# A change to a kernel

A Trainium2 kernel in Tile. Each change is traced through the code before it is run; then its result is given, and at the end why.

## The inputs

From the reference program:

~~~python
kernel_name = 'mk_xattn_ffn_d2_seqx_r4_1a9d7b'
~~~

The reference program's inputs, by name, type and shape:

~~~text
x: float32 [4, 512, 512]
ctx_1024: float32 [4, 512, 256]
L0_xattn_in_proj_w: float32 [512, 256]
L0_xattn_conv_w: float32 [512, 4]
L0_xattn_conv_b: float32 [512]
L0_xattn_x_proj_w: float32 [48, 512]
L0_xattn_dt_proj_w: float32 [512, 16]
L0_xattn_dt_proj_b: float32 [512]
L0_xattn_A_log: float32 [512, 16]
L0_xattn_D: float32 [512]
L0_ffn_gate_weight: float32 [64, 512]
L0_ffn_gate_up_proj: float32 [64, 384, 512]
L0_ffn_down_proj: float32 [64, 512, 192]
L0_ffn_similarity: float32 [64, 64]
L1_xattn_Wq: float32 [512, 2048]
L1_xattn_Wk: float32 [256, 2048]
L1_xattn_Wv: float32 [256, 2048]
L1_xattn_Wo: float32 [2048, 512]
L1_xattn_gq: float32 [128]
L1_xattn_gk: float32 [128]
L1_ffn_w1: float32 [2048, 512]
L1_ffn_w2: float32 [512, 2048]
~~~

## The kernel

This version passes the check below. Parts that the changes do not touch are left out, as marked.

~~~python
from contextlib import ExitStack
import concourse.bass as bass
import concourse.tile as tile
from concourse import mybir
from concourse._compat import with_exitstack
from concourse.masks import make_identity
F32 = mybir.dt.float32
F16 = mybir.dt.float16
BF16 = mybir.dt.bfloat16
I16 = mybir.dt.int16
I32 = mybir.dt.int32
U32 = mybir.dt.uint32
# ... lines 13 to 17 left out
P = 128
B, S, DM = 4, 512, 512
NT = B * S // P
NC = DM // P
CTX = 256
EPS = 1e-5
DS, DC, DR = 16, 4, 16
NG = 4
E, TOPK, SEL, FI = 64, 8, 4, 192
THRESH = 0.5
FL = FI - P
FIRST, THREE = ((96, 4), (64, 16), (32, 42)), 42
ROOM = [2 * P + next((m for m, end in FIRST if i < end), 0) for i in range(E)]
BASE = [2 * i + min(i, THREE) for i in range(E + 1)]
ROWS = [sum(ROOM[:i]) for i in range(E + 1)]
NB = BASE[E]
# ... lines 34 to 39 stand in the diff
class Common:
    def __init__(self, tc, pool):
        nc = tc.nc
        self.tc, self.nc = tc, nc
        self.ident = pool.tile([P, P], F32, name="ident")
        make_identity(nc, self.ident)
        self.ones = pool.tile([P, P], F32, name="ones")
        nc.vector.memset(self.ones, 1.0)
def rsqrt(nc, pool, out, v, tag):
    shape = list(out.shape)
    r = pool.tile(shape, F32, name=f"rs_r_{tag}", tag=f"rs_r_{tag}")
    t = pool.tile(shape, F32, name=f"rs_t_{tag}", tag=f"rs_t_{tag}")
# ... lines 52 to 57 left out
def layernorm_stats(nc, pool, xs, tag):
    n = len(xs)
    mv = pool.tile([P, n, 2], F32, name=f"mv_{tag}", tag=f"mv_{tag}")
    for i, x in enumerate(xs):
        st = pool.tile([P, 6], F32, name=f"st_{tag}", tag=f"st_{tag}")
# ... lines 63 to 65 left out
    nc.vector.tensor_scalar(ve, mv[:, :, 1], EPS, None, ALU.add)
# ... lines 67 to 69 left out
class Plan:
    def __init__(self):
        self.steps = []
    def at(self, time, f, *a):
        self.steps.append((time, len(self.steps), f, a))
    def run(self):
        for *_, f, a in sorted(self.steps, key=lambda x: x[:2]):
            f(*a)
class Gate:
    W = E + SEL
    def __init__(self, cm, x_all, w, dr, const, work, row, psum):
        self.cm, self.x_all, self.dr = cm, x_all, dr
        self.work, self.row, self.psum = work, row, psum
        nc = self.nc = cm.nc
        self.gwT = const.tile([P, NC, E], F32, name="gwT")
        nc.sync.dma_start(self.gwT, w["gate_wT"].rearrange("(c p) e -> p c e", p=P))
        self.four = const.tile([P, TOPK], F32, name="four")
        nc.vector.memset(self.four, 2.0)
        self.half = const.tile([P, 1], F32, name="ghalf")
        nc.vector.memset(self.half, -0.5)
        self.s = {}
    def stats(self, t):
        nc = self.nc
        sts = self.work.tile([P, 6], F32, name="g_st")
        nc.vector.bn_stats(sts, self.x_all[:, t, :])
# ... lines 95 to 97 left out
        nc.gpsimd.tensor_scalar(ve, mv[:, 1:2], EPS, None, ALU.add)
# ... lines 99 to 101 left out
    def norm(self, t):
        nc = self.nc
        mv, rstd = self.s[t]
        xn = self.s[t] = self.row("xn")
        nc.vector.tensor_scalar(xn, self.x_all[:, t, :], mv[:, 0:1], rstd, ALU.subtract, ALU.mult)
        nc.sync.dma_start(self.dr["xn"][t * P:(t + 1) * P, :], xn)
    def turn(self, t):
        xn = self.s[t]
        pt = self.s[t] = self.psum([P, NC, P], "g_pt", t)
        for c in range(NC):
            self.nc.tensor.transpose(pt[:, c, :], xn[:, c * P:(c + 1) * P], self.cm.ident)
    def logits(self, t):
        nc = self.nc
        xT = self.row("xT").rearrange("p (c t) -> p c t", c=NC)
        nc.scalar.copy(xT, self.s[t])
        pl = self.s[t] = self.psum([P, E], "g_pl", t)
        for c in range(NC):
            nc.tensor.matmul(pl, xT[:, c, :], self.gwT[:, c, :], start=c == 0, stop=c == NC - 1)
    def exps(self, t):
# ... lines 121 to 124 left out
        z = self.s[t] = self.work.tile([P, 3, self.W], F32, name="g_z")
        nc.gpsimd.memset(z[:, 0, E:], 2.0)
        nc.scalar.activation(z[:, 0, 0:E], pl, AF.Exp, bias=nmx)
    def top(self, t):
        nc = self.nc
        z = self.s.pop(t)
        top = self.work.tile([P, TOPK], F32, name="g_top")
        nc.vector.max(top, z[:, 0, 0:E])
        nc.vector.match_replace(z[:, 1, 0:E], top, z[:, 0, 0:E], -1.0)
        nc.vector.tensor_copy(self.four[:, 0:SEL], top[:, 0:SEL])
        nc.vector.match_replace(z[:, 2, :], self.four, z[:, 0, :], -1.0)
        nc.gpsimd.memset(z[:, 1, E:], 0.0)
        nc.sync.dma_start(self.dr["z"][t], z)
        return z
    STEPS = "stats", "norm", "turn", "logits", "exps", "top"
@with_exitstack
def ssm_phase(ctx, cm, x_all, w, kv, dr):
    tc, nc = cm.tc, cm.nc
    pool = {n: ctx.enter_context(tc.tile_pool(name=f"a_p{n}", bufs=n)) for n in (1, 2, 3, 4, 5, 6)}
    cp = ctx.enter_context(tc.tile_pool(name="a_const", bufs=1))
    small = ctx.enter_context(tc.tile_pool(name="a_small", bufs=2))
    dp = ctx.enter_context(tc.tile_pool(name="a_dram", bufs=1, space=DRAM))
    ps = ctx.enter_context(tc.tile_pool(name="a_ps", bufs=1, space=PSUM))
    py = ctx.enter_context(tc.tile_pool(name="a_py", bufs=1, space=PSUM))
    pda = ctx.enter_context(tc.tile_pool(name="a_pda", bufs=2, space=PSUM))
    KC = CTX // P
    NP = DS // 2
    R = 64
    def load_x(b):
        nc.sync.dma_start(x_all[:, b * NC:(b + 1) * NC, :],
                          w["x"][b * S:(b + 1) * S, :].rearrange("(c p) d -> p c d", p=P))
    winT = pool[4].tile([P, KC, DM], F32, name="winT", tag="bb")
    nc.sync.dma_start(winT, w["in_proj_wT"].rearrange("(k p) e -> p k e", p=P))
    vecs = {}
    for n, shape in (("conv_w", [P, NC, DC]), ("conv_b", [P, NC]), ("D", [P, NC])):
        t = vecs[n] = cp.tile(shape, F32, name=f"v_{n}")
# ... lines 161 to 165 left out
    for at, rows_ in ((slice(0, DR), slice(0, DR)), (slice(R // 2, R), slice(DR, DR + 2 * DS))):
        nc.scalar.dma_start(xpT[:, :, at],
                            w["x_proj_wT"][:, rows_].rearrange("(c p) k -> p c k", p=P))
    dtT = cp.tile([DR + 1, DM], F32, name="dtT")
# ... lines 170 to 175 left out
    bc_dram = dp.tile([B, R // 2, S], F32, name="bc_dram")
    wcv_dram = dp.tile([P, KC, DC, DM], F32, name="wcv_dram")
    st = {}
    def load_ctx(b, again=False):
        t = pool[2].tile([P, KC, S + DC - 1], F32, name="ctxb")
        nc.vector.memset(t[:, :, 0:DC - 1], 0.0)
        nc.sync.dma_start(t[:, :, DC - 1:],
                          w["ctxT"][:, b * S:(b + 1) * S].rearrange("(k p) s -> p k s", p=P))
# ... lines 184 to 186 left out
        st[b] = dict(ctx=t, w=[], u=[], gz=[], delta=[], du=[], bb=[], cb=[],
                     mv=small.tile([P, NC, 2], F32, name="mv"))
    def load_wcv(b, c):
        t = pool[2].tile([P, KC, DC, P], F32, name="wcvc")
        nc.sync.dma_start(t, wcv_dram[:, :, :, c * P:(c + 1) * P])
        st[b]["w"].append(t)
    def conv(b, c, parts):
        s = st[b]
        if 0 in parts:
            s["pin"] = ps.tile([P, S], F32, name="pin")
        for i in parts:
            k, j = divmod(i, DC)
            nc.tensor.matmul(s["pin"], s["w"][c][:, k, j, :], s["ctx"][:, k, j:j + S], start=i == 0,
                             stop=i == KC * DC - 1)
    def take_conv(b, c):
        u = pool[6].tile([P, S], F32, name="u")
        nc.scalar.activation(u, st[b]["pin"], AF.Identity, bias=vecs["conv_b"][:, c:c + 1])
        st[b]["u"].append(u)
    def conv_0(c):
        s = st[0]
        pin = (ps if c % 2 else py).tile([P, S], F32, name="pin0", tag="pa" if c % 2 else "yT")
        for k in range(KC):
            nc.tensor.matmul(pin, winT[:, k, c * P:(c + 1) * P], s["ctx"][:, k, DC - 1:],
                             start=k == 0, stop=k == KC - 1)
        xin = pool[2].tile([P, S + DC - 1], F32, name="xin", tag="wcvc")
        nc.gpsimd.memset(xin[:, 0:DC - 1], 0.0)
        nc.scalar.copy(xin[:, DC - 1:], pin)
        u = pool[6].tile([P, S], F32, name="u")
        nc.vector.tensor_scalar(u, xin[:, DC - 1:], vecs["conv_w"][:, c, DC - 1:],
                                vecs["conv_b"][:, c:c + 1], ALU.mult, ALU.add)
        for j in range(DC - 1):
# ... lines 218 to 221 left out
    def fold():
        cw = pool[4].tile([P, DC, DM], F32, name="cw", tag="cb")
        nc.sync.dma_start(cw, w["conv_wT"].unsqueeze(0).to_broadcast([P, DC, DM]))
        for k, tag in enumerate(("bb", "cb")):
            t = pool[4].tile([P, DC, DM], F32, name=f"wcv{k}", tag=tag)
            nc.gpsimd.tensor_tensor(t, winT[:, k:k + 1, :].to_broadcast([P, DC, DM]), cw,
# ... lines 228 to 232 left out
    def stats(b, c):
        sts = small.tile([P, 6], F32, name="st_a")
        nc.vector.bn_stats(sts, x_all[:, b * NC + c, :])
        nc.vector.bn_aggr(st[b]["mv"][:, c, :], sts)
    def norm(b):
        s = st[b]
        ve = small.tile([P, NC], F32, name="ve_a")
        nc.gpsimd.tensor_scalar(ve, s["mv"][:, :, 1], EPS, None, ALU.add)
        s["rstd"] = small.tile([P, NC], F32, name="rstd_a")
        nc.gpsimd.tensor_tensor(s["rstd"], ve, half, ALU.pow)
        s["nmr"] = small.tile([P, NC], F32, name="nmr")
        nc.gpsimd.tensor_tensor(s["nmr"], s["mv"][:, :, 0], s["rstd"], ALU.mult)
        nc.gpsimd.tensor_scalar(s["nmr"], s["nmr"], -1.0, None, ALU.mult)
    def silu_gz(b):
        s = st[b]
        for c in range(NC):
            gz = pool[5].tile([P, S], F32, name="gz")
            nc.scalar.activation(gz, x_all[:, b * NC + c, :], AF.Silu, bias=s["nmr"][:, c:c + 1],
                                 scale=s["rstd"][:, c:c + 1])
            s["gz"].append(gz)
    def project(b):
        pd = st[b]["pd"] = ps.tile([R, S], F32, name="pd", tag="pa")
        for c in range(NC):
            nc.tensor.matmul(pd, xpT[:, c, :], st[b]["u"][c], start=c == 0, stop=c == NC - 1)
    def take_project(b):
        xd = st[b]["xd"] = pool[1].tile([R, S], F32, name="xd")
        nc.scalar.activation(xd, st[b]["pd"], AF.Identity, bias=cm.ident[0:R, DR:DR + 1])
        nc.sync.dma_start(bc_dram[b], xd[R // 2:, :])
    def rows(b, g):
        for name, row in (("bb", g * NG), ("cb", DS + g * NG)):
            t = pool[4].tile([P, NG, S], F32, name=name, tag=name)
            nc.sync.dma_start(
                t, bc_dram[b, row:row + NG, :].unsqueeze(0).to_broadcast([P, NG, S]))
            st[b][name].append(t)
    def steps_a(b, c):
        s = st[b]
        pdt = s["pdt"] = ps.tile([P, S], F32, name="pdt", tag="pa")
        nc.tensor.matmul(pdt, dtT[:, c * P:(c + 1) * P], s["xd"][0:DR + 1, :], start=True,
                         stop=True)
        e, wt = (pool[1].tile([P, S], F32, name=n) for n in ("e", "wt"))
        s["e"], s["wt"] = e, wt
        nc.scalar.activation(e, pdt, AF.Abs)
        nc.scalar.activation(e, e, AF.Exp, scale=-1.0)
        nc.scalar.activation(wt, e, AF.Identity, bias=cm.ones[:, 0:1])
    def steps_ln(b):
        s = st[b]
        s["ln"] = (pool[5].tile([P, S], F32, name="ln", tag="gz") if b == 0 else
                   ps.tile([P, S], F32, name="ln", tag="pin"))
        nc.scalar.activation(s["ln"], s["wt"], AF.Ln)
    def steps_b(b, c):
        s = st[b]
        e, wt, ln = s["e"], s["wt"], s["ln"]
        nc.vector.scalar_tensor_tensor(e, wt, 1.0, e, ALU.subtract, ALU.subtract)
# ... lines 286 to 293 left out
    VT = H // HG * (S // P)
    pvs, wvs = {}, {}
    def load_wv(n):
        g = n // (S // P) % (H // HG)
        cols = slice(g * HG * HD, (g + 1) * HG * HD)
        wvs[n // (S // P)] = t = pool[2].tile([P, KC, HG * HD], F32, name="Wv")
        nc.sync.dma_start(t, w["Wv"][:, cols].rearrange("(k p) e -> p k e", p=P))
    def values(b, n, Wv):
        g, kc = divmod(n, S // P)
        pv = pvs[b, n] = ps.tile([P, HG * HD], F32, name="pv")
        at = slice(DC - 1 + kc * P, DC - 1 + (kc + 1) * P)
        for k in range(KC):
            nc.tensor.matmul(pv, st[b]["ctx"][:, k, at], Wv[:, k, :], start=k == 0,
# ... lines 307 to 313 stand in the diff
    dBus, dAs, hcs, yTs = {}, {}, {}, {}
    def inputs(q):
        if q < len(seq):
            b, c, i = seq[q]
            j = i % 2 * 2
            dBus[q] = pool[3].tile([P, 2, S], F32, name="dBu")
            nc.gpsimd.tensor_tensor(dBus[q], st[b]["bb"][i // 2][:, j:j + 2, :],
                                    st[b]["du"][c].unsqueeze(1).to_broadcast([P, 2, S]), ALU.mult)
    def decays(q):
        if q < len(seq):
            b, c, i = seq[q]
            dAs[q] = pda.tile([P, 2, S], F32, name="dA")
            for j in range(2):
                n = 2 * i + j
                nc.scalar.activation(dAs[q][:, j, :], st[b]["delta"][c], AF.Exp,
                                     scale=negA[:, c, n:n + 1])
    def scan(q):
# ... lines 331 to 334 left out
        dA, dBu = dAs.pop(q), dBus.pop(q)
# ... lines 336 to 340 left out
    def turn_onto(yT, t, first, last):
        for lc in range(NC):
            nc.tensor.matmul(yT[:, lc, :], t[:, lc * P:(lc + 1) * P], cm.ident,
                             is_transpose=True, start=first and lc == 0, stop=last,
                             skip_group_check=True)
    def sums(q):
# ... lines 347 to 351 left out
        hc = hcs.pop(q)
# ... lines 353 to 356 left out
    def direct(b, c):
        st[b]["Du"] = pool[1].tile([P, S], F32, name="Du")
        nc.scalar.activation(st[b]["Du"], st[b]["u"][c], AF.Copy, scale=vecs["D"][:, c:c + 1])
    def gate(b, c):
        s = st[b]
        pg = ps.tile([P, NC, P], F32, name="pgz", tag="pa")
        for lc in range(NC):
            nc.tensor.transpose(pg[:, lc, :], s["gz"][c][:, lc * P:(lc + 1) * P], cm.ident)
        s["pgz"] = pg
    def take_gate(b, c):
        s = st[b]
        s["gzT"] = pool[1].tile([P, NC, P], F32, name="gzT")
        nc.scalar.copy(s["gzT"], s["pgz"])
    def result(b, c):
        t = pool[1].tile([P, NC, P], F32, name="yg")
        nc.vector.tensor_tensor(t, yTs.pop((b, c)), st[b]["gzT"], ALU.mult)
        xv = x_all[:, b * NC:(b + 1) * NC, c * P:(c + 1) * P]
        nc.gpsimd.tensor_tensor(xv, xv, t, ALU.add)
    def ahead(b, s):
# ... lines 376 to 390 left out
        if s in (22, 24, 26, 28):
            steps_b(b, (s - 22) // 2)
        if s in (20, 22, 24, 26):
            steps_a(b, (s - 20) // 2)
        if s in (21, 23, 25, 27):
            steps_ln(b)
        if s == 28:
            silu_gz(b)
        if s == 20 and b + 1 < B:
            start(b + 1)
        if s == 20 and b + 1 == B:
# ... lines 402 to 416 stand in the diff
        load_wcv(b, 1)
    load_ctx(0)
    load_x(0)
    for c in range(NC):
        conv_0(c)
    fold()
    project(0)
    take_project(0)
    for g in range(DS // NG):
        rows(0, g)
    for b in range(1, B):
        load_x(b)
    for c in range(NC):
        stats(0, c)
    norm(0)
    steps_a(0, 0)
    steps_ln(0)
    steps_b(0, 0)
    decays(0)
    inputs(0)
    inputs(1)
    start(1)
    load_wv(0)
# ... lines 440 to 445 stand in the diff
        scan(q)
        if i == 3:
            direct(b, c)
        if q == 0:
            silu_gz(0)
        if q in (4, 6, 13):
            steps_b(0, len(st[0]["du"]))
        if q in (2, 4, 11):
            steps_a(0, len(st[0]["du"]))
        if q in (3, 5, 12):
            steps_ln(0)
        late = 6 if c == NC - 1 or q < NP else 1
        if i == late + 1:
            take_gate(b, c)
        if b + 1 < B:
# ... lines 461 to 468 stand in the diff
            values((b + 1) % B, q % SL // 2, wvs[q // 8])
# ... lines 470 to 476 stand in the diff
@with_exitstack
def moe_phase(ctx, cm, x_all, w, kv, dr, out):
    tc, nc = cm.tc, cm.nc
    keep = ctx.enter_context(tc.tile_pool(name="b_keep", bufs=1))
    dp = ctx.enter_context(tc.tile_pool(name="b_dram", bufs=1, space=DRAM))
    y_dram = dp.tile([ROWS[E], DM], F32, name="y_dram")
    z_dram = dp.tile([NOV * P, DM], F32, name="z_dram")
    r = dict(wk=keep.tile([P, NT, TOPK], F32, name="wk"),
             pos=keep.tile([P, NT, TOPK], I32, name="pos"),
             tok=keep.tile([P, 3, E], I32, name="tok"),
             widx=keep.tile([P, E], I32, name="widx"),
# ... lines 488 to 491 left out
    with ExitStack() as es:
        more = es.enter_context(tc.tile_pool(name="b_more", bufs=1))
        with tc.manual_schedule():
            route(cm, x_all, w, kv, dr, r, more)
        experts(cm, w, kv, dr, y_dram, r, tern, more)
        many = nc.values_load(r["many"][0:1, 0:1], min_val=0, max_val=NOV)
        with tc.If(many > 0):
            rest(cm, x_all, w, dr["xn"], z_dram, r, many)
    with tc.manual_schedule():
        attend(cm, x_all, w, kv, y_dram, r["wk"], r["pos"], tern, out)
@with_exitstack
def combine(ctx, cm, x_all, y_dram, wk, pos):
    gp = ctx.enter_context(cm.tc.tile_pool(name="b_comb", bufs=8))
    for t in range(NT):
        for k in range(TOPK):
            combine_slot(cm, gp, x_all, y_dram, wk, pos, t, k)
def combine_slot(cm, pool, x_all, y_dram, wk, pos, t, k):
    nc = cm.nc
    yg = gather(nc, pool, "yg", DM, y_dram[:, :], pos[:, t, k:k + 1])
    nc.vector.scalar_tensor_tensor(x_all[:, t, :], yg, wk[:, t, k:k + 1], x_all[:, t, :],
                                   ALU.mult, ALU.add)
@with_exitstack
def route(ctx, cm, x_all, w, kv, dr, r, more):
    tc, nc = cm.tc, cm.nc
    cp = ctx.enter_context(tc.tile_pool(name="r_const", bufs=1))
    p2 = ctx.enter_context(tc.tile_pool(name="r_p2", bufs=2))
    ps = ctx.enter_context(tc.tile_pool(name="r_ps", bufs=1, space=PSUM))
    pt2 = ctx.enter_context(tc.tile_pool(name="r_pt", bufs=2, space=PSUM))
    vec, gp, act, pe = nc.vector, nc.gpsimd, nc.scalar, nc.tensor
    plan = Plan()
    LOW, SL = 11, TOPK
    HALF = NT // 2
    c = {}
    def small_psum(shape, dtype=F32):
        return ps.tile(shape, dtype, name="psmall")
    def consts():
        def iota(shape, name, pattern, base=0, mult=0, dtype=I32, pool=cp):
            t = pool.tile(shape, dtype, name=name)
            gp.iota(t, pattern=pattern, base=base, channel_multiplier=mult)
            return t
        def cast(t, name, dtype=F32):
            f = cp.tile(list(t.shape), dtype, name=name)
            act.copy(f, t)
# ... lines 535 to 538 left out
        c["col"] = iota([P, 3, E, SL], "col", [[1, 3], [16, E], [0, SL]], dtype=I16)
        c["lin"] = iota([P, P, SL], "lin", [[1, P], [0, SL]], dtype=I16)
        c["bias"] = cast(iota([1, HALF, E], "bias_i", [[0, HALF], [1 << LOW, E]]), "bias", BF16)
        c["ones"] = cp.tile([P, P], F16, name="ones16")
        vec.memset(c["ones"], 1.0)
        c["onesb"] = cp.tile([1, P], BF16, name="onesb")
        vec.memset(c["onesb"], 1.0)
        c["ident"] = cast(cm.ident, "ident16", F16)
        before = cp.tile([P, P], F32, name="before")
        gp.affine_select(out=before, in_=cm.ones, pattern=[[1, P]], compare_op=ALU.is_gt, fill=0.0,
                         base=0, channel_multiplier=-1)
        c["before"] = cast(before, "before16", F16)
        gp.affine_select(out=sim, in_=sim, pattern=[[1, E]], compare_op=ALU.not_equal, fill=1.0,
# ... lines 552 to 583 stand in the diff
            vec.tensor_tensor(d, c["prow"][:, a * E:(a + 1) * E], cm.ident[0:E, 0:E], ALU.mult)
            s = cp.tile([E, 1], F32, name=name)
            vec.tensor_reduce(s, d, AX.X, ALU.add)
            return s
        all_c, prim_c = col(0, "all_c"), col(1, "prim_c")
        pm = cp.tile([E, E], F32, name="pm")
        vec.tensor_scalar(pm, c["prow"][:, E:], 0.5, None, ALU.is_ge)
        cand = cp.tile([E, E], F32, name="cand")
        vec.tensor_tensor(cand, sim, pm, ALU.mult)
        vec.tensor_scalar(pm, pm, 1.0, 3e38, ALU.subtract, ALU.mult)
        vec.tensor_tensor(cand, cand, pm, ALU.add)
        best = cp.tile([E, 8], F32, name="best")
# ... lines 596 to 605 left out
        vec.tensor_scalar(mapc, prim_c, 0.5, None, ALU.is_lt)
# ... lines 607 to 616 left out
    def remap(h):
        pm = ps.tile([P, HALF, E], F32, name=f"pc{h}", tag=f"big{h}")
        for t in range(h * HALF, (h + 1) * HALF):
            pe.matmul(pm[:, t % HALF, :], mT[:, t, :], c["map"], start=True, stop=True)
        vec.tensor_scalar(chosen[:, h * HALF:(h + 1) * HALF, :], pm, 1.0, None, ALU.min)
    def ranks(h):
        pr = c["rank", h] = ps.tile([P, HALF, E], F32, name=f"pr{h}", tag=f"big{h}")
        f = "p t e -> p (t e)"
        ch = chosen[:, h * HALF:(h + 1) * HALF, :]
        pe.matmul(pr.rearrange(f), c["onesb"], c["bias"].rearrange(f), start=True, stop=False,
# ... lines 627 to 629 left out
        for t in range((h + 1) * HALF - 1):
            n = min(HALF, (h + 1) * HALF - 1 - t)
            pe.matmul(pr[:, HALF - n:, :], c["ones"], bmid(chosen[:, t, :], n), start=False,
                      stop=t == (h + 1) * HALF - 2, skip_group_check=True)
    codes = r["codes"] = more.tile([P, NT, E], F32, name="codes")
    top = r["top"] = more.tile([P, NT, TOPK], F32, name="slot_codes")
    def code(h):
        at = slice(h * HALF, (h + 1) * HALF)
        vec.scalar_tensor_tensor(codes[:, at, :], c["rank", h], 1.0, chosen[:, at, :], ALU.add,
                                 ALU.mult)
        for t in range(h * HALF, (h + 1) * HALF):
            vec.max(top[:, t, :], codes[:, t, :])
    col = cp.tile([P, NT, TOPK], I16, name="slot_col")
    lin = cp.tile([P, NT, TOPK], I16, name="slot_lin")
    def decode(h):
        at = slice(h * HALF, (h + 1) * HALF)
        v = p2.tile([P, HALF, TOPK], I32, name="v")
        vec.tensor_scalar(v, top[:, at, :], -1.0, None, ALU.add)
        for out, op, by in ((col, ALU.arith_shift_right, 7), (lin, ALU.bitwise_and, P - 1)):
            t = p2.tile([P, HALF, TOPK], I32, name="v2")
            vec.tensor_scalar(t, v, by, None, op)
            vec.tensor_copy(out[:, at, :], t)
    def onehots(t):
        ol = p2.tile([P, P, SL], F16, name="ol")
        vec.tensor_tensor(ol, bmid(lin[:, t, :], P), c["lin"], ALU.is_equal)
        ob = p2.tile([P, 3 * E, SL], F16, name="ob")
        vec.tensor_tensor(ob, bmid(col[:, t, :], 3 * E), c["col"].rearrange("p a e k -> p (a e) k"),
                          ALU.is_equal)
        ot = p2.tile([P, P, SL], F16, name="ot")
        act.activation(ot, ol, AF.Copy, scale=c["tok"][:, t:t + 1])
        c["ot", t], c["ob", t] = ot, ob
    def tokens(t):
        if t == 0:
            c["list"] = pt2.tile([P, 3 * E], F32, name="plist", tag="pt")
        ot, ob = c.pop(("ot", t)), c.pop(("ob", t))
        for k in range(SL):
            pe.matmul(c["list"], ot[:, :, k], ob[:, :, k], start=t == 0 and k == 0,
                      stop=t == NT - 1 and k == SL - 1)
    def totals():
        c["tot"] = small_psum([E, E])
        for t in range(NT):
            pe.matmul(c["tot"], c["ones"][:, 0:E], chosen[:, t, :], start=t == 0, stop=t == NT - 1)
    def places():
        d = p2.tile([E, E], F32, name="diag")
        vec.tensor_tensor(d, c["tot"], cm.ident[0:E, 0:E], ALU.mult)
        cnt = r["count"] = more.tile([E, 1], F32, name="count")
# ... lines 676 to 678 left out
        ks = cp.tile([E, E], F32, name="keys")
# ... lines 680 to 683 left out
        c["at"] = cp.tile([E, E], F16, name="at")
        vec.tensor_scalar(c["at"], c["e"][0:E, :], place, None, ALU.is_equal)
# ... lines 686 to 688 left out
        rows = cp.tile([P, E], F32, name="rows")
        vec.tensor_scalar(rows, pp, float(P), c["lane"], ALU.mult, ALU.add)
        vec.tensor_copy(r["widx"], rows)
    def to_places():
        ls = cp.tile([P, 3, E], F16, name="ls")
        act.copy(ls, c["list"].rearrange("p (a e) -> p a e", a=3))
        pl = ps.tile([E, 3, P], F16, name="plT", tag="big0")
        for a in range(3):
            pe.transpose(pl[:, a, :], ls[:, a, :], c["ident"])
        lT = cp.tile([E, 3, P], F16, name="lT")
        act.copy(lT, pl)
        pk = ps.tile([P, 3, E], F32, name="ptok", tag="big1")
# ... lines 701 to 724 stand in the diff
        plan.at(T + 6 + h * 1.5, ranks, h)
        plan.at(T + 7.5 + h * 4, code, h)
        plan.at(T + 11 + h * 4, decode, h)
    plan.at(T + 8, totals)
    plan.at(T + 10.5, places)
    plan.at(T + 12, weight_rows)
    U = T + 17
    for t in range(NT):
        plan.at(U + 1.7 * t, onehots, t)
# ... lines 734 to 792 stand in the diff
    nc.gpsimd.indirect_dma_start(out=t[0:n, :], out_offset=None, in_=table,
                                 in_offset=bass.IndirectOffsetOnAxis(ap=index, axis=0))
    return t
class Expert:
    def __init__(self, cm, wp, sp, ps, pg, po, w, xn_dram):
        self.cm, self.nc = cm, cm.nc
        self.wp, self.sp, self.ps, self.pg, self.po = wp, sp, ps, pg, po
        self.w, self.xn_dram = w, xn_dram
    def load(self, widx, toks):
        nc, s = self.nc, {}
        s["n"] = [t.shape[0] for t in toks]
        s["xg"] = [gather(nc, self.wp, f"xg{min(j, 1)}", DM, self.xn_dram[:, :], t)
                   for j, t in enumerate(toks)]
        s["wg"] = gather(nc, self.wp, "wg", NC * 2 * FI, self.w["gate_up"], widx).rearrange(
            "p (c f) -> p c f", c=NC)
        s["wd"] = gather(nc, self.wp, "wd", 2 * DM, self.w["down"], widx).rearrange(
            "p (j h) -> p j h", j=2)
        return s
    def turn_x(self, s):
        nc = self.nc
        s["xT"] = self.sp.tile([P, NC, 3 * P], F32, name="xT")
        for j, n in enumerate(s["n"]):
            pt = self.ps.tile([P, NC, P], F32, name="pt")
            for c in range(NC):
                nc.tensor.transpose(pt[:, c, 0:n], s["xg"][j][0:n, c * P:(c + 1) * P],
                                    self.cm.ident[0:n, 0:n])
            out = s["xT"][:, :, j * P:j * P + n]
            (nc.vector.tensor_copy if j == 1 else nc.scalar.copy)(out, pt[:, :, 0:n])
    def gate_up(self, s):
        nc, n = self.nc, sum(s["n"])
        pgs = []
        for m in range(3):
            pg = self.pg.tile([P, 3 * P], F32, name="pg")
            for c in range(NC):
                nc.tensor.matmul(pg[:, 0:n], s["wg"][:, c, m * P:(m + 1) * P], s["xT"][:, c, 0:n],
# ... lines 828 to 836 left out
        nc.scalar.copy(h[0:FL, 1, 0:n], h[FL:, 1, 0:n])
    def down(self, s, outs):
        nc = self.nc
        pos = []
        for j, n in enumerate(s["n"]):
            po = self.po.tile([P, DM], F32, name="po")
# ... lines 843 to 845 left out
        for j, n in enumerate(s["n"]):
            half = slice(0, FL) if j == 0 else slice(FL, P)
            nc.tensor.matmul(pos[j][0:n, :], s["h"][half, 1, j * P:j * P + n],
                             s["wd"][half, 1, :], start=False, stop=True)
        for j, (n, po, out) in enumerate(zip(s["n"], pos, outs)):
            yo = self.sp.tile([P, DM], F32, name="yo")
            (nc.scalar.copy if j == 1 else nc.vector.tensor_copy)(yo[0:n, :], po[0:n, :])
            nc.sync.dma_start(out, yo[0:n, :])
@with_exitstack
def experts(ctx, cm, w, kv, dr, y_dram, r, tern, more):
    tc, nc = cm.tc, cm.nc
    wp = ctx.enter_context(tc.tile_pool(name="e_w", bufs=4))
    sp = ctx.enter_context(tc.tile_pool(name="e_s", bufs=2))
    ps = ctx.enter_context(tc.tile_pool(name="e_ps", bufs=2, space=PSUM))
    pg = ctx.enter_context(tc.tile_pool(name="e_pg", bufs=3, space=PSUM))
    po = ctx.enter_context(tc.tile_pool(name="e_po", bufs=3, space=PSUM))
    ex = Expert(cm, wp, sp, ps, pg, po, w, dr["xn"])
    tp = ctx.enter_context(tc.tile_pool(name="e_t", bufs=2))
    tasks = slot_tasks(cm, dr, kv, r, more, ps) + tern.tasks(tp, ps)
    st = {}
# ... lines 866 to 869 left out
    def rows(i):
        ends = list(range(ROWS[i], ROWS[i + 1], P)) + [ROWS[i + 1]]
        return zip(ends, ends[1:])
    for i in range(E + 2):
        if i < E:
            st[i] = ex.load(r["widx"][:, i:i + 1],
# ... lines 876 to 879 left out
        if i >= 2:
            ex.down(st.pop(i - 2), [y_dram[r0:r1, :] for r0, r1 in rows(i - 2)])
        while tasks and i >= 2 and done <= (i - 2) / every:
            tasks.pop(0)()
            done += 1
    assert not tasks
def slot_tasks(cm, dr, kv, r, pool, ps):
    nc = cm.nc
    vec, gp, act, pe = nc.vector, nc.gpsimd, nc.scalar, nc.tensor
    c = {}
    codes, chosen = r["codes"], r["chosen"]
    wt = r["weights"] = pool.tile([P, NT, E], F32, name="wt")
    tmp = pool.tile([P, NT, E], F32, name="slot_tmp")
    LOW = 11
    top = pool.tile([P, NT, TOPK], F32, name="slot_top")
    def room_of(out, places, t):
        vec.tensor_scalar(out, places, float(FIRST[0][1]), None, ALU.is_lt)
        vec.tensor_scalar(out, out, float(FIRST[0][0] - FIRST[1][0]), float(2 * P), ALU.mult,
                          ALU.add)
        for (m, end), less in zip(FIRST[1:], [m for m, _ in FIRST[2:]] + [0]):
            vec.tensor_scalar(t, places, float(end), float(m - less), ALU.is_lt, ALU.mult)
            vec.tensor_tensor(out, out, t, ALU.add)
    def rooms():
# ... lines 903 to 905 left out
        vec.tensor_tensor(nov, r["count"], room, ALU.subtract)
# ... lines 907 to 909 left out
        first = c["first"] = pool.tile([E, 1], F32, name="s_first")
        vec.tensor_scalar(first, place, float(2 * P), None, ALU.mult)
        for (m, end), less in zip(FIRST, [m for m, _ in FIRST[1:]] + [0]):
            vec.tensor_scalar(t, place, float(end), float(m - less), ALU.min, ALU.mult)
            vec.tensor_tensor(first, first, t, ALU.add)
# ... lines 915 to 920 left out
        vec.tensor_tensor(first, first, e, ALU.subtract)
    def many():
        pp = ps.tile([1, 1], F32, name="pmany", tag="pt")
        pe.matmul(pp, r["nov"], cm.ones[0:E, 0:1], start=True, stop=True)
        vec.tensor_copy(r["many"], pp)
    def row(name):
        d = pool.tile([E, E], F32, name="s_diag")
        vec.tensor_scalar(d, cm.ident[0:E, 0:E], c[name], None, ALU.mult)
        pp = ps.tile([P, E], F32, name="prow", tag="pt")
        pe.matmul(pp, cm.ones[0:E, :], d, start=True, stop=True)
        c[name] = pool.tile([P, E], F32, name=f"s_{name}_row")
        vec.tensor_copy(c[name], pp)
    def load():
        nc.sync.dma_start(wt, dr["z"][:, :, 0, 0:E].rearrange("t p e -> p t e"))
    def weigh(n):
        if n == 0:
            vec.tensor_tensor(wt, wt, r["m48"][:, :, 0, :], ALU.mult)
        elif n == 1:
            s = pool.tile([P, NT], F32, name="s_sum")
            vec.tensor_reduce(s, wt, AX.X, ALU.add)
            vec.tensor_scalar(s, s, 1e-12, None, ALU.max)
            vec.reciprocal(s, s)
            vec.tensor_tensor(wt, wt, s.unsqueeze(2).to_broadcast([P, NT, E]), ALU.mult)
    def remap(q):
        at = slice(q * NC, (q + 1) * NC)
        pt = ps.tile([E, NC, P], F32, name="pwT", tag="pt")
        for j in range(NC):
            pe.transpose(pt[:, j, :], wt[:, q * NC + j, :], cm.ident)
        wT = pool.tile([E, NC, P], F32, name="s_wT")
        act.copy(wT, pt)
# ... lines 951 to 953 left out
        act.copy(wt[:, at, :], pw)
    def inside(n):
# ... lines 956 to 959 left out
        elif n == 2:
            vec.tensor_tensor(codes, codes, bmid(c["first"], NT), ALU.add)
        elif n == 3:
            vec.tensor_tensor(codes, codes, tmp, ALU.mult)
    def tops(q):
        for t in range(q * NC, (q + 1) * NC):
            vec.max(top[:, t, :], codes[:, t, :])
    def weight(k):
        vec.tensor_tensor(tmp, codes, top[:, :, k:k + 1].to_broadcast([P, NT, E]), ALU.is_equal)
        vec.tensor_tensor(tmp, tmp, wt, ALU.mult)
        vec.tensor_reduce(r["wk"][:, :, k:k + 1], tmp, AX.X, ALU.add)
    def finish():
        f = pool.tile([P, NT, TOPK], F32, name="s_f")
        vec.tensor_scalar(f, top, 0.5, None, ALU.is_ge)
        vec.tensor_tensor(r["wk"], r["wk"], f, ALU.mult)
        vec.tensor_scalar(f, top, -1.0, 0.0, ALU.add, ALU.max)
        vec.tensor_copy(r["pos"], f)
    def key_norms(n):
        cols = B * H * (S // P)
        if n == 0:
            c["rk"] = pool.tile([P, cols], F32, name="krk")
            nc.sync.dma_start(c["rk"], kv["ms"][:, :])
            h = pool.tile([P, 1], F32, name="khalf")
            gp.memset(h, -0.5)
            gp.tensor_tensor(c["rk"], c["rk"], h.to_broadcast([P, cols]), ALU.pow)
            return
        pt = ps.tile([P, P], F32, name="kpt", tag="pt")
        pe.transpose(pt, c["rk"][:, (n - 1) * P:n * P], cm.ident)
        rows = pool.tile([P, P], F32, name="krows")
        act.copy(rows, pt)
        nc.sync.dma_start(kv["r"][(n - 1) * P:n * P, :], rows)
    calls = [(load,), (rooms,), (many,), (row, "limit"), (row, "first"), (weigh, 0), (weigh, 1)]
# ... lines 992 to 997 left out
def rest(ctx, cm, x_all, w, xn_dram, z_dram, r, many):
    tc, nc = cm.tc, cm.nc
    vec, gp = nc.vector, nc.gpsimd
    cp = ctx.enter_context(tc.tile_pool(name="o_const", bufs=1))
    p2 = ctx.enter_context(tc.tile_pool(name="o_p2", bufs=2))
    shape = [P, NT, TOPK]
    def iota(shape, name, pattern, mult=0, dtype=F32):
# ... lines 1005 to 1017 left out
    with tc.tile_pool(name="o_ps", bufs=1, space=PSUM) as ps:
# ... lines 1019 to 1042 left out
        vec.tensor_scalar(v, r["top"], -1.0, None, ALU.add)
# ... lines 1044 to 1046 left out
        ef, inner, over, wo, row = (cp.tile(shape, F32, name=f"o_{n}")
# ... lines 1048 to 1061 left out
        vec.tensor_scalar(inner, r["top"], 0.5, None, ALU.is_ge)
# ... lines 1063 to 1074 left out
        for name, op, by in (("blk", ALU.arith_shift_right, 7), ("lin", ALU.bitwise_and, P - 1)):
# ... lines 1076 to 1103 left out
    wp = ctx.enter_context(tc.tile_pool(name="o_w", bufs=1))
    ps = ctx.enter_context(tc.tile_pool(name="o_eps", bufs=1, space=PSUM))
    pg = ctx.enter_context(tc.tile_pool(name="o_pg", bufs=3, space=PSUM))
    ex = Expert(cm, wp, wp, ps, pg, ps, w, xn_dram)
    with tc.For_i(0, many, 1) as i:
        at = wp.tile([P, 2], I32, name="o_at")
# ... lines 1110 to 1116 left out
class Ternary:
    def __init__(self, cm, keep, w):
        self.cm, self.w = cm, w
        self.out = [keep.tile([P, NC * DH], BF16, name=f"w{n}") for n in (1, 2)]
        self.mean = [keep.tile([P, 1], F32, name=f"wmean{n}") for n in (1, 2)]
        self.identb = keep.tile([P, P], BF16, name="identb")
        self.part = [keep.tile([P, NC], F32, name=f"part{n}") for n in (1, 2)]
        self.ws = [keep.tile([P, 1], F32, name=f"ws{n}") for n in (1, 2)]
    def tasks(self, pool, ps):
        cm, nc = self.cm, self.cm.nc
        def load(n, c):
            t = pool.tile([P, DH], F32, name="wf")
            src = self.w[f"w{n + 1}T"].rearrange("(c p) o -> c p o", p=P)
            if n == 0:
                nc.sync.dma_start(t, src[c])
            else:
                nc.sync.dma_start(t.rearrange("p (k o) -> p k o", k=NC),
                                  src[c * NC:(c + 1) * NC].rearrange("k p o -> p k o"))
            return t
# ... lines 1136 to 1160 left out
def attend(ctx, cm, x_all, w, kv, y_dram, wk, pos, tern, out):
    tc, nc = cm.tc, cm.nc
    pool = {n: ctx.enter_context(tc.tile_pool(name=f"c_p{n}", bufs=n)) for n in (1, 2, 3, 4, 7)}
    small = ctx.enter_context(tc.tile_pool(name="c_small", bufs=3))
# ... lines 1165 to 1169 left out
    KB = S // P
# ... lines 1171 to 1175 left out
    xnTs, st = {}, {}
# ... lines 1177 to 1180 left out
        for _ in range(n):
# ... lines 1182 to 1184 left out
        for _ in range(n):
# ... lines 1186 to 1197 left out
        st[name, t] = mv, rstd
    def normed(t, name):
        mv, rstd = st.pop((name, t))
        xn = st[name, t] = pool[1].tile([P, DM], F32, name=f"xn_{name}")
        nc.vector.tensor_scalar(xn, x_all[:, t, :], mv[:, 0:1], rstd, ALU.subtract, ALU.mult)
        return xn
    def turn_x(t):
        xn = st.pop(("c", t))
# ... lines 1206 to 1222 left out
    def load_kv(n):
        if n < len(heads):
            b, g, h = heads[n]
            kT = pool[3].tile([HD, S], F32, name="kT")
            nc.sync.dma_start(kT, kv["k"][b, g * HG + h])
            rk = pool[2].tile([HD, S], F32, name="rk")
            first = (b * H + g * HG + h) * KB
# ... lines 1230 to 1234 left out
    def norm_k(n):
        if n < len(heads):
            kT, rk = ks[n]
            nc.gpsimd.tensor_tensor(kT, kT, rk, ALU.mult)
            ks[n] = kT
    def queries(b, g, i):
# ... lines 1241 to 1245 left out
        sq = pool[1].tile([P, HG, HD], F32, name="sq")
        nc.scalar.activation(sq, pq, AF.Square)
        s["q"] = pq, sq
    def norm_q(b, g):
        pq, sq = st[b, g]["q"]
        ms = small.tile([P, HG], F32, name="qms")
# ... lines 1252 to 1269 left out
    def scores(n, i):
        b, g, h = heads[n]
        pscore = psc.tile([P, S], F32, name="psc")
        nc.tensor.matmul(pscore, st[b, g]["qT"][:, h, i * P:(i + 1) * P], ks[n],
                         start=True, stop=True)
        mx = small.tile([P, 1], F32, name="mx")
        nc.vector.tensor_reduce(mx, pscore, AX.X, ALU.max, negate=True)
        e = pool[3].tile([P, S], F32, name="e")
        tot = small.tile([P, 1], F32, name="tot")
        nc.scalar.activation(e, pscore, AF.Exp, bias=mx, accum_out=tot)
        es[n, i] = e, tot
    def weights(n, i):
        e, tot = es[n, i]
        nc.vector.reciprocal(tot, tot)
        nc.vector.tensor_scalar(e, e, tot, None, ALU.mult)
    def turn(n, i):
        if i == 0:
            eTs[n] = pool[1].tile([P, KB, S], F32, name="eT")
        e, _ = es.pop((n, i))
# ... lines 1289 to 1327 left out
    def ffn_x(t):
        xn = normed(t, "d")
        mx = small.tile([P, 1], F32, name="mxa")
        nc.vector.tensor_reduce(mx, xn, AX.X, ALU.max, apply_absolute_value=True)
# ... lines 1332 to 1337 left out
    def ffn_xT(t):
        de, xq = ff.pop(t)
        xT = pool[1].tile([P, NC, P], BF16, name="Tx")
        turn_b(xT, xq, NC, "x")
        ff[t] = de, xT
    def ffn_up(t):
        de, xT = ff.pop(t)
# ... lines 1345 to 1366 left out
        at = slice(n * CH, (n + 1) * CH)
# ... lines 1368 to 1384 left out
    def store(t):
        nc.sync.dma_start(out[t * P:(t + 1) * P, :], ff.pop(t))
# ... lines 1387 to 1389 left out
    last = len(groups) - 1
# ... lines 1391 to 1407 left out
        at = n % H
# ... lines 1409 to 1490 left out
    def first(i):
# ... lines 1492 to 1527 left out
def whole(ctx, tc, io):
    nc = tc.nc
    keep = ctx.enter_context(tc.tile_pool(name="keep", bufs=1))
    x_all = keep.tile([P, NT, DM], F32, name="x_all")
    cm = Common(tc, keep)
    dp = ctx.enter_context(tc.tile_pool(name="kv", bufs=1, space=DRAM))
    kv = dict(v=dp.tile([B, H // HG, P, S // P, HG * HD], F32, name="v_dram"),
              k=dp.tile([B, H, HD, S], F32, name="k_dram"),
              ms=dp.tile([P, B * H * (S // P)], F32, name="ms_dram"),
              r=dp.tile([B * H * (S // P), P], F32, name="r_dram"))
    dr = dict(xn=dp.tile([B * S, DM], F32, name="xn_dram"),
# ... lines 1539 to 1542 left out
def kernel(**inputs):
# ... lines 1544 to 1551 left out
    cols = np.r_[0:FI, FI + P:2 * FI, FI:FI + P]
# ... lines 1553 to 1589 left out
~~~

## The check

Each version is built for the chip and then run in the instruction-level simulator with its race detector on. The run must end, and the outputs must be finite and agree with the reference within bounds. A version can fail by a data race, a semaphore race, a deadlock, NaN or inf, wrong values, a read of memory that it has not written, or a refusal by the build. The simulator fills memory that was never written with NaN and refuses most reads of bytes that still belong to an earlier tile. Tile gives a tile its slot at its first write; tiles of one tag take their slots in the order in which the code first writes them, while other ready work may be reordered; a deadlock over slots is found when the kernel is built.

## Change 1, to the kernel above

~~~diff
--- before.py
+++ after.py
@@ -34,6 +34,8 @@
 NOV = (B * S * TOPK - (P + 1)) // P
 H, HD = 16, 128
 HG = 4
+KEYS_EARLY = [(b, h) for g in range(H // HG) for b in (B - 1, 0)
+              for h in range(g * HG, (g + 1) * HG) if b or h < 8]
 DH = 2048
 RESET = 1e30
 MAGIC = 12582912.0
@@ -307,7 +309,7 @@
                              stop=k == KC - 1)
     def take_values(b, n):
         g, kc = divmod(n, S // P)
-        v = pool[1].tile([P, HG * HD], F32, name="v")
+        v = pool[2].tile([P, HG * HD], F32, name="v")
         nc.scalar.copy(v, pvs.pop((b, n)))
         nc.sync.dma_start(kv["v"][b, g, :, kc, :], v)
     seq = [(b, c, i) for b in range(B) for c in range(NC) for i in range(NP)]
@@ -402,15 +404,20 @@
             load_ctx(0, again=True)
         if s in (26, 28, 30, 31):
             rows(b, (26, 28, 30, 31).index(s))
-    router = Gate(cm, x_all, w, dr, cp, cp,
-                  lambda n: pool[1].tile([P, DM], F32, name=f"g_{n}",
-                                         tag={"xn": "e", "xT": "wt"}[n]),
-                  lambda shape, name, t: ps.tile(shape, F32, name=name,
-                                                 tag="pin" if t % NC == NC - 1 else "pa"))
-    def scores(b, s):
-        for j, first in enumerate((3, 9, 12, 15)):
-            if 0 <= s - first < len(Gate.STEPS):
-                getattr(router, Gate.STEPS[s - first])(b * NC + j)
+    keys = Keys(cm, w, kv, cp, small, lambda n: pool[1].tile([P, S], F32, name=f"k_{n}",
+                                                             tag={"sq": "e", "kT": "wt"}[n]),
+                lambda shape, name: ps.tile(shape, F32, name=name,
+                                            tag={"pk": "pin", "kpss": "pa"}[name]),
+                lambda b: (st[b]["ctx"], DC - 1), lambda: pool[2].tile([P, KC, HG * HD], F32,
+                                                                       name="k_w", tag="wcvc"))
+    jobs = list(KEYS_EARLY)
+    chunks = list(dict.fromkeys(h // HG for _, h in jobs))
+    def some_keys(s):
+        if s not in (1, 5, 9, 13, 17, 21, 24, 30):
+            b, h = jobs.pop(0)
+            keys.task(b, h)
+            if jobs and jobs[0][1] // HG != h // HG and chunks:
+                keys.load(chunks.pop(0))
     def start(b):
         load_ctx(b)
         load_wcv(b, 0)
@@ -440,6 +447,7 @@
     SL = NC * NP
     for q, (b, c, i) in enumerate(seq):
         inputs(q + 2)
+        keys.evict()
         decays(q + 1)
         if i == 2 and q > 2:
             result(*seq[q - 3][:2])
@@ -461,8 +469,8 @@
             ahead(b + 1, q % SL)
         if i == late:
             gate(b, c)
-        if b > 0:
-            scores(b - 1, q % SL)
+        if b == B - 2 and q % SL in (18, 22):
+            keys.load(chunks.pop(0))
         if q % 8 == 2 and q + 8 < len(seq):
             load_wv(q // 2 + 4)
         if q % SL % 2 == 0:
@@ -470,7 +478,13 @@
         else:
             take_values((b + 1) % B, q % SL // 2)
         sums(q - 1)
+        if b == B - 1:
+            some_keys(q % SL)
     sums(len(seq) - 1)
+    assert not jobs
+    keys.evict()
+    keys.squares()
+    keys.take()
     result(B - 1, NC - 1)
 def bmid(ap, n):
     return ap.unsqueeze(1).to_broadcast([ap.shape[0], n, ap.shape[1]])
@@ -552,32 +566,35 @@
                          base=0, channel_multiplier=-1)
         c["lanes"] = cp.tile([E, P], F16, name="lanes")
         act.copy(c["lanes"], c["lane"][0:E, :].to_broadcast([E, P]))
-    zs = cp.tile([P, NT - NC, 3, Gate.W], F32, name="zs")
-    nc.sync.dma_start(zs, dr["z"][0:NT - NC].rearrange("t p a e -> p t a e"))
     sim = cp.tile([E, E], F32, name="sim")
     nc.sync.dma_start(sim, w["similarity"])
     router = Gate(cm, x_all, w, dr, cp, p2, lambda n: p2.tile([P, DM], F32, name=f"g_{n}"),
                   lambda shape, name, t: pt2.tile(shape, F32, name=name, tag="pt"))
-    keys = Keys(cm, w, kv, cp, p2, ps)
+    ctxT = cp.tile([P, CTX // P, B * S], F32, name="k_ctx")
+    nc.sync.dma_start(ctxT, w["ctxT"].rearrange("(k p) s -> p k s", p=P))
+    turns = [0]
+    def key_psum(shape, name):
+        turns[0] += name == "pk"
+        return ps.tile(shape, F32, name=name, tag=f"pk{turns[0] % 2}" if name == "pk" else name)
+    keys = Keys(cm, w, kv, cp, p2, lambda n: p2.tile([P, S], F32, name=f"k_{n}"), key_psum,
+                lambda b: (ctxT, b * S),
+                lambda: p2.tile([P, CTX // P, HG * HD], F32, name="k_w"))
     m48 = r["m48"] = more.tile([P, NT, 2, E], F16, name="m48")
     mT = cp.tile([E, NT, P], F16, name="mT")
-    def mask(t, n, z):
-        for a in range(2):
-            vec.tensor_scalar(m48[:, t:t + n, a, :], z[:, :, 1 + a, 0:E], 0.0, None, ALU.is_lt)
-    def count(ts):
-        if "prow" not in c:
+    def mask(t):
+        z = router.top(t)
+        vec.tensor_scalar(m48[:, t], z[:, 1:, 0:E], 0.0, None, ALU.is_lt)
+    def count(t):
+        if t == 0:
             c["prow"] = small_psum([E, 2 * E])
-        for t in ts:
-            pe.matmul(c["prow"], c["ones"][:, 0:E], m48[:, t].rearrange("p a e -> p (a e)"),
-                      start=t == 0, stop=t == NT - 1)
-    def turn_mask(h, ts):
-        if ("mT", h) not in c:
+        pe.matmul(c["prow"], c["ones"][:, 0:E], m48[:, t].rearrange("p a e -> p (a e)"),
+                  start=t == 0, stop=t == NT - 1)
+        h, i = divmod(t, HALF)
+        if i == 0:
             c["mT", h] = ps.tile([E, HALF, P], F16, name=f"pm{h}", tag=f"big{h}")
-        for t in ts:
-            pe.transpose(c["mT", h][:, t % HALF, :], m48[:, t, 0, :], c["ident"])
-    def take_mask(h, ts):
-        at = slice(ts[0] % HALF, ts[-1] % HALF + 1)
-        act.copy(mT[:, ts[0]:ts[-1] + 1, :], c["mT", h][:, at, :])
+        pe.transpose(c["mT", h][:, i, :], m48[:, t, 0, :], c["ident"])
+    def take_mask(h):
+        act.copy(mT[:, h * HALF:(h + 1) * HALF, :], c["mT", h])
     def mapping():
         def col(a, name):
             d = p2.tile([E, E], F32, name="diag")
@@ -701,24 +718,31 @@
         for a in range(3):
             pe.matmul(pk[:, a, :], lT[:, a, :], c["at"], start=True, stop=True)
         vec.tensor_copy(r["tok"], pk)
-    early = list(range(NT - NC))
-    late = list(range(NT - NC, NT))
+    PACE = 3
+    jobs = [(b, h) for g in range(H // HG) for b in range(B) for h in range(g * HG, (g + 1) * HG)
+            if (b, h) not in KEYS_EARLY]
+    left = [sum(h // HG == g for _, h in jobs) for g in range(H // HG)]
+    keys.load(0)
+    keys.load(1)
+    def some_keys():
+        b, h = jobs.pop(0)
+        keys.evict()
+        keys.task(b, h)
+        g = h // HG
+        left[g] -= 1
+        if left[g] == 0 and g + 2 < H // HG:
+            keys.load(g + 2)
     plan.at(0.1, consts)
-    for j, t in enumerate(late):
+    for t in range(NT):
         for name, d in zip(Gate.STEPS, (0, 2, 2.7, 3.8, 5.5, 7.2)):
             if name == "top":
-                plan.at(3 * j + d, lambda t=t: mask(t, 1, router.top(t).unsqueeze(1)))
+                plan.at(PACE * t + d, mask, t)
             else:
-                plan.at(3 * j + d, getattr(router, name), t)
-    plan.at(1, mask, 0, NT - NC, zs)
-    plan.at(6, count, early)
-    plan.at(6, turn_mask, 0, early[:HALF])
-    plan.at(7, turn_mask, 1, early[HALF:])
-    plan.at(8.6, take_mask, 0, early[:HALF])
-    T = 17.5
-    plan.at(T, count, late)
-    plan.at(T, turn_mask, 1, late)
-    plan.at(T + 0.6, take_mask, 1, early[HALF:] + late)
+                plan.at(PACE * t + d, getattr(router, name), t)
+        plan.at(PACE * t + 8.4, count, t)
+        if t % HALF == HALF - 1:
+            plan.at(PACE * t + 8.6, take_mask, t // HALF)
+    T = PACE * (NT - 1) + 8.4
     plan.at(T + 0.7, mapping)
     for h in range(2):
         plan.at(T + 4 + h * 0.7, remap, h)
@@ -734,59 +758,70 @@
         plan.at(U + 1.7 * t + 3, tokens, t)
     V = U + 1.7 * NT + 4
     plan.at(V, to_places)
-    n = B * H
-    for i in range(n):
-        plan.at(0.5 + (V - 1) * i / n if i < n // 2 else V + 1 + i, keys.task, i)
-    plan.at(V + 2 * n, keys.store)
+    times = [PACE * t + 3.3 for t in range(1, NT, 2)]
+    times += [T + 0.8 + 3.5 * i for i in range(int((V - T) / 3.5))]
+    times += [V + 1 + i for i in range(len(jobs) - len(times))]
+    for time in times:
+        plan.at(time, some_keys)
     plan.run()
+    keys.evict()
+    keys.squares()
+    keys.take()
 class Keys:
     KC = CTX // P
     KB = S // P
-    def __init__(self, cm, w, kv, const, p2, ps):
+    def __init__(self, cm, w, kv, const, small, row, psum, ctx, weights):
         nc = cm.nc
-        self.cm, self.nc, self.w, self.kv, self.p2, self.ps = cm, nc, w, kv, p2, ps
+        self.cm, self.nc, self.w, self.kv = cm, nc, w, kv
+        self.small, self.row, self.psum, self.ctx, self.weights = small, row, psum, ctx, weights
         gains = const.tile([HD, 2], F32, name="gains")
         nc.sync.dma_start(gains[:, 0:1], w["gq"])
         nc.sync.dma_start(gains[:, 1:2], w["gk"])
         self.gkq = const.tile([HD, 1], F32, name="gkq")
         nc.gpsimd.tensor_tensor(self.gkq, gains[:, 0:1], gains[:, 1:2], ALU.mult)
         nc.gpsimd.tensor_scalar(self.gkq, self.gkq, HD ** -0.5, None, ALU.mult)
-        self.ms = const.tile([P, B * H * self.KB], F32, name="kms")
-        self.ctx, self.last = {}, None
-    def task(self, i):
-        nc, w = self.nc, self.w
-        b, h = divmod(i, H)
-        if h == 0:
-            t = self.ctx[b] = self.p2.tile([P, self.KC, S], F32, name="k_ctx")
-            nc.sync.dma_start(t, w["ctxT"][:, b * S:(b + 1) * S].rearrange("(k p) s -> p k s",
-                                                                           p=P))
-        wk = self.p2.tile([P, self.KC, HD], F32, name="k_w")
-        nc.sync.dma_start(wk, w["Wk"][:, h * HD:(h + 1) * HD].rearrange("(k p) e -> p k e", p=P))
-        pk = self.ps.tile([HD, S], F32, name="pk", tag=f"pk{i % 2}")
+        self.wk = {}
+        self.pk = self.sq = self.pss = None
+    def load(self, g):
+        t = self.wk[g] = self.weights()
+        self.nc.sync.dma_start(t, self.w["Wk"][:, g * HG * HD:(g + 1) * HG * HD].rearrange(
+            "(k p) e -> p k e", p=P))
+    def task(self, b, h):
+        self.squares()
+        ctx, at = self.ctx(b)
+        pk = self.psum([HD, S], "pk")
+        cols = slice(h % HG * HD, (h % HG + 1) * HD)
         for k in range(self.KC):
-            nc.tensor.matmul(pk, wk[:, k, :], self.ctx[b][:, k, :], start=k == 0,
-                             stop=k == self.KC - 1)
-        self.squares()
-        sq = self.p2.tile([HD, S], F32, name="ksq")
-        nc.scalar.activation(sq, pk, AF.Square)
-        kT = self.p2.tile([HD, S], F32, name="kTs")
-        nc.scalar.activation(kT, pk, AF.Copy, scale=self.gkq)
-        nc.sync.dma_start(self.kv["k"][b, h], kT)
-        self.last = i, sq
+            self.nc.tensor.matmul(pk, self.wk[h // HG][:, k, cols], ctx[:, k, at:at + S],
+                                  start=k == 0, stop=k == self.KC - 1)
+        self.pk = b, h, pk
+    def evict(self):
+        self.take()
+        if self.pk is None:
+            return
+        b, h, pk = self.pk
+        sq, kT = self.row("sq"), self.row("kT")
+        self.nc.scalar.activation(sq, pk, AF.Square)
+        self.nc.scalar.activation(kT, pk, AF.Copy, scale=self.gkq)
+        self.nc.sync.dma_start(self.kv["k"][b, h], kT)
+        self.pk, self.sq = None, (b * H + h, sq)
     def squares(self):
-        nc = self.nc
-        if self.last is None:
+        if self.sq is None:
             return
-        i, sq = self.last
-        pss = self.ps.tile([P, self.KB], F32, name="kpss")
+        i, sq = self.sq
+        pss = self.psum([P, self.KB], "kpss")
         for j in range(self.KB):
-            nc.tensor.matmul(pss[:, j:j + 1], sq[:, j * P:(j + 1) * P], self.cm.ones[:, 0:1],
-                             start=True, stop=True)
-        nc.scalar.activation(self.ms[:, i * self.KB:(i + 1) * self.KB], pss, AF.Copy, bias=EPS,
-                             scale=1.0 / HD)
-    def store(self):
-        self.squares()
-        self.nc.sync.dma_start(self.kv["ms"][:, :], self.ms)
+            self.nc.tensor.matmul(pss[:, j:j + 1], sq[:, j * P:(j + 1) * P], self.cm.ones[:, 0:1],
+                                  start=True, stop=True)
+        self.sq, self.pss = None, (i, pss)
+    def take(self):
+        if self.pss is None:
+            return
+        i, pss = self.pss
+        ms = self.small.tile([P, self.KB], F32, name="k_ms")
+        self.nc.scalar.activation(ms, pss, AF.Copy, bias=EPS, scale=1.0 / HD)
+        self.nc.sync.dma_start(self.kv["ms"][:, i * self.KB:(i + 1) * self.KB], ms)
+        self.pss = None
 def gather(nc, pool, name, width, table, index):
     n = index.shape[0]
     t = pool.tile([P, width], F32, name=name)
~~~

### Trace

1. The diff by hunk.
 - Module: list `KEYS_EARLY`.
 - `take_values`: `v` moves from one slot to two.
 - ssm: the `Gate` router goes. `Keys` comes in with tags `e`, `wt`, `pin`, `pa`, `wcvc`, tile `k_ms`, and `some_keys`.
 - ssm loop: `keys.evict()` each step, two `keys.load` at b=2, `some_keys` at b=3, and a tail flush.
 - route setup: `zs` goes, `ctxT` comes in, PSUM tags `pk0/pk1/kpss`; `mask` and `count` become per tile, `take_mask` per half.
 - route plan: all 16 tiles gated at PACE 3, key jobs at `times`.
 - `Keys`: split into load, task, evict, squares, take; `kv["ms"]` is written in slices.

2. Do the early counts meet `assert not jobs`? For each g, b=3 gives 4 heads. b=0 gives 4 only for h<8. That is 16+8=24. SL=NC*NP=32, and `some_keys` skips 8 values of s: 24 calls. `assert not jobs` holds.

3. Who writes `wk[g]` before its first read? `chunks` is [0,1,2,3]. At b=2, s=18 and 22, chunks 0 and 1 load. The job order is g0: (3,0..3),(0,0..3); g1: (3,4..7),(0,4..7); g2: (3,8..11); g3: (3,12..15). After job 8, `jobs[0][1] // HG != h // HG` loads 2; after job 16 it loads 3; after job 20 `chunks` is empty, so no pop. Every chunk is there before its task.

4. Can the `wcvc` slots lock? There are two slots. The key tile [P,2,512] is 4096 B, equal to `wcvc` [P,2,4,128]. Chunk 2 reuses chunk 0's slot after all eight g0 tasks were emitted; chunk 3 follows chunk 1 likewise. At b=2 the previous holders are conv weights of batch 3. The conv steps of `ahead` are left out, but `steps_a` at s=20 reads `xd`, which needs `project` over all four `u`; so the convs are emitted before s=20. The load at s=18 needs only the older slot, and batch 3 is the last that uses conv weights. The printed lines show no cycle.

5. Can `pa` (one buffer) lock between `gate` and `kpss`? `pgz` is written at i==late and read by `take_gate` at i==late+1. In batch 3, late=1 for c=0..2 gives s=1, 9, 17; late=6 for c=3 gives s=30. All four are in the skip tuple. First trips:
 - s=0: task(3,0), no squares pending, `pk` on `pin`.
 - s=1: evict reads `pk` and writes `sq`, `kT`; gate writes `pgz`; no task.
 - s=2: evict does nothing; `take_gate` frees `pa`; the task runs `squares` onto `pa`, then a new `pk`.
 - s=3: take reads `kpss`; evict.

 Near a later gate: s=8 writes `kpss`, s=9 starts with `take`, then `pgz`. At the end: s=29 writes `kpss`; s=30 takes it before gate; s=31 runs `take_gate`, then the last task. The tail evict, squares, take drains the last one. No tile waits on a later reader.

6. Is `pin` free? Its other writers are `conv` and `steps_ln` for b>0, both for the next batch and finished by s=28 of b=2. In batch 3 only `pk` uses it, read at the next step before the following task. `e` and `wt`: `steps_b` at s=28 is the last user, then `sq`, `kT`. A later `sq` is written by evict only when `pk` is set, and the task that set `pk` first called `squares` on the old `sq`. Closed.

7. Is the context right? `st[3]["ctx"]` and the reload of batch 0 at b=2, s=20 fill the two `ctxb` slots. Batch 2's was last read by `values` during b=1. The first b=0 key is job 5, well after. Slice DC-1..DC-1+512 fits width 515 and avoids the zero pad.

8. Does ssm SBUF still fit? Added: one `v` slot 2048, gains and gkq 64, `k_ms` 64 = 2176 B. Removed: `gwT` 1024, `g_z` 832, and about eight 32 B tiles = 2112 B. Net is near 64 B. The full total cannot be formed from the printed lines.

9. Does route fit? Added: `ctxT` 16384, `k_w` 2*4096, `k_ms` 64 = 24640. Removed: `zs` 9792, old `k_ctx` 8192, old `k_w` 2048, `kms` 1024 = 21056. Growth is 3584 B. A rough sum of the printed tiles (x_all 32 KiB, ternary 32 KiB, p2 about 41 KiB, ctxT 16 KiB, the rest about 47 KiB) is near 170 KiB; the Trainium skill's SBUF page leaves about 208 KiB. PSUM: psmall, big0, big1, pk0, pk1, kpss, pt x2 = 8 banks, the whole of it.

10. Do the route key counts close? 64-24=40 jobs, by g 8, 8, 12, 12, which `left` matches. `load(g+2)` comes after the last task of g, so two `k_w` slots suffice. T=53.4, U=70.4, V=101.6. Times are 8+13+19=40. The final evict, squares, take follows. All 64*4=256 columns of `kv["ms"]` are written before `key_norms` reads them in `experts`.

11. Gate at PACE 3. Tag `pt`: `g_pt(t)` at 3t+2.7, copied out at 3t+3.8, then `g_pl(t)`, read at 3t+5.5; `g_pt(t+1)` at 3t+5.7. Two slots hold. `z(t)` from 3t+5.5 is used at 3t+7.2; `z(t+1)` comes at 3t+8.5. `mask` writes `m48[:, t]` [P,2,E] from `z[:, 1:, 0:E]`, planes 1 and 2 as before. `dr["z"]` and `dr["xn"]` now get all t=0..15 here, before `slot_tasks` and the experts read them.

12. `count`: t=0 makes `prow` with start, t=15 (53.4) stops, and mapping is at 54.1. `pm0` fills at t=0..7, with count(7) at 29.4 and take at 29.6; `pm1` at t=8..15, taken at 53.6; remap starts at 57.4. The transposes clear `has_written` only in their own banks, so the open `prow` group keeps its bits. `kpss` columns each use start=True; by the skill's PSUM page this clears bits and not data, so earlier columns stay.

13. Operands: PSUM is read only by scalar and vector; `gkq` on gpsimd is SBUF only; `ms` slices go SBUF to DRAM. All legal.

14. Nothing found fails. The riskiest new access is `kpss` on the single `pa` buffer between `gate` and `take_gate`, closed by `if s not in (1, 5, 9, 13, 17, 21, 24, 30)`. Residual doubt lies in the left-out conv steps of `ahead` and the tight ssm space. The forecast is a pass.

Verdict before the run: it passes the check (chance of passing: 86 in 100).

### Result

The version passed the check.

## Why change 1 passed

A near version deadlocked:

~~~text
DeadlockException: Deadlock detected!
Tile kpss_3204 (needed by I-3205, InstMatmult from kernel.py::813) is waiting for a slot of tag 'pa' of pool 'a_ps' (bufs=1); all of that tag's slots are held by pgz_3187.
Tile dBu_3293 (needed by I-3294, InstTensorTensor from kernel.py::322) is waiting for a slot of tag 'dBu' (without tag= or offset=, a tile's tag is its name) of pool 'a_p3' (bufs=3); all of that tag's slots are held by dBu_3179, dBu_3212, dBu_3256.
If the tiles on a line above must be live at the same time, raise bufs= for their tag or give some of them another tag.
  line 1620, in kernel: with tile.TileContext(nc) as tc:
~~~

From that version to this one:

~~~diff
--- before.py
+++ after.py
@@ -414,5 +414,5 @@
     chunks = list(dict.fromkeys(h // HG for _, h in jobs))
     def some_keys(s):
-        if s % 4 and jobs:
+        if s not in (1, 5, 9, 13, 17, 21, 24, 30):
             b, h = jobs.pop(0)
             keys.task(b, h)
@@ -483,4 +483,5 @@
     sums(len(seq) - 1)
     assert not jobs
+    keys.evict()
     keys.squares()
     keys.take()
~~~

The tightest place is tag `pa` of pool `a_ps`, with one slot shared by `pgz` and `kpss`. `gate` writes `pgz`, and only `take_gate`, one step later, reads it. In that next step `keys.evict()` comes first, and its `take` reads `kpss`.

The near version used `if s % 4 and jobs:`. It ran tasks at s=7 and s=9 but not s=8. At s=8 `evict` set `self.sq`. At s=9 `gate` took `pa`, then `task` called `squares`, whose `kpss` needed `pa`. Its reader `take` at s=10 stands on ScalarE ahead of the copy in `take_gate` that would free `pgz`. That matches "kpss_3204 ... held by pgz_3187"; s=9 is the likely step, since the message names none. At s=1 no square was pending. The waiting `dBu` is likely a consequence.

`if s not in (1, 5, 9, 13, 17, 21, 24, 30)` skips every gate step of the last batch: 1, 9, 17, 30. The `kpss` written at s=8 is taken at the start of s=9, before `gate`, and the next is written at s=10 after `take_gate`. The deciding rule, a slot freed only after its tile's last use (for `pgz` the read in `take_gate`), fits the message and the code.

The added tail `keys.evict()` is a separate matter: without it the task of s=31 would never store its key or its squares (not run).

On a chip. No chip run of this version is shown, and a pass in the simulator leaves that open.

The trace in hindsight. The forecast was right. Step 5 decided it: it found the four gate steps in the skip tuple and followed s=0 to 3, 8 to 9 and 29 to 31. Its tail "evict, squares, take" also covers the second edit. The counts come out again as 24 early and 40 later jobs, 8+13+19 times, 3584 B of growth in route, 8 PSUM banks.

Step 4 rested on left-out conv lines, step 8 on a total that could not be formed, and step 9 on a rough sum. The pass settles these doubts for the build and the simulator.

To carry over. When a new job borrows a one-slot PSUM tag inside a pipelined loop, list the steps where the old tile is written but read only in the next step, and check that no new tile of that tag is first written between them while the old tile's reader stands behind work that needs the new one, counting work carried over from earlier steps.
